# Ordering of the edge-MLP table PT against the x rows beneath it: zeroing of the last block, copy of the high halves, and waits on the park of x

A Trainium2 kernel in raw Bass, reviewed for correctness before it was run.

## The reference

~~~python
import numpy as np
import jax
import jax.numpy as jnp
def _softmax(x, axis=-1):
    return jax.nn.softmax(x, axis=axis)
def _gelu(x):
    return jax.nn.gelu(x, approximate=True)
def _silu(x):
    return jax.nn.silu(x)
def _sigmoid(x):
    return jax.nn.sigmoid(x)
def _layernorm(x, axis=-1, eps=1e-05):
    m = jnp.mean(x, axis=axis, keepdims=True)
    v = jnp.var(x, axis=axis, keepdims=True)
    return (x - m) / jnp.sqrt(v + eps)
def _scatter_add(tgt, idx, src, axis=0):
    return tgt.at[idx].add(src)
def _segment_sum(src, seg, n):
    return jax.ops.segment_sum(src, seg, n)
kernel_name = 'mk_gnn_preln_d4_gnn_r32_3507f9'
def setup_inputs(seed: int=0):
    np.random.seed(seed)
    _w = jnp.asarray
    def _rec_inputs():
        import jax
        import jax.numpy as jnp
        _gk = jax.random.key(seed)
        x = -0.0002117 + 1 * jax.random.normal(jax.random.fold_in(_gk, 1), (3125, 256), jnp.float32)
        src = jax.random.randint(jax.random.fold_in(_gk, 2), (50000,), 0, 3125, jnp.int32)
        dst = jax.random.randint(jax.random.fold_in(_gk, 3), (50000,), 0, 3125, jnp.int32)
        _o = jnp.argsort(dst, stable=True)
        src = src[_o]
        dst = dst[_o]
        edge_weight = jax.random.uniform(jax.random.fold_in(_gk, 13), (50000,), jnp.float32, 0.0, 0.999998)
        edge_weight_n2 = jax.random.uniform(jax.random.fold_in(_gk, 14), (50000,), jnp.float32, 0.0, 0.999998)
        return (x, src, dst, edge_weight, edge_weight_n2)
    x, src, dst, edge_weight, edge_weight_n2 = _rec_inputs()
    def _L0_gnn_setup():
        import jax, jax.numpy as jnp
        import numpy as np
        N = 3125
        D = 256
        E = 9375
        BN_EPS = 1e-05
        def _batchnorm(x, gamma, beta):
            mean = jnp.mean(x, axis=0)
            var = jnp.var(x, axis=0)
            return (x - mean) * jax.lax.rsqrt(var + BN_EPS) * gamma + beta
        key = jax.random.key(seed)
        ks = jax.random.split(key, 8)
        h = jax.random.normal(ks[0], (N, D), dtype=jnp.float32)
        edge_index = jax.random.randint(ks[1], (2, E), 0, N, dtype=jnp.int64)
        W1 = jax.random.normal(ks[2], (D, 2 * D), dtype=jnp.float32) / np.sqrt(D)
        b1 = jnp.zeros((2 * D,), dtype=jnp.float32)
        g1 = jnp.ones((2 * D,), dtype=jnp.float32)
        bt1 = jnp.zeros((2 * D,), dtype=jnp.float32)
        W2 = jax.random.normal(ks[3], (2 * D, D), dtype=jnp.float32) / np.sqrt(2 * D)
        b2 = jnp.zeros((D,), dtype=jnp.float32)
        g2 = jnp.ones((D,), dtype=jnp.float32)
        bt2 = jnp.zeros((D,), dtype=jnp.float32)
        eps_gin = jnp.zeros((), dtype=jnp.float32)
        return {'h': h, 'edge_index': edge_index, 'W1': W1, 'b1': b1, 'g1': g1, 'bt1': bt1, 'W2': W2, 'b2': b2, 'g2': g2, 'bt2': bt2, 'eps_gin': eps_gin}
    _L0_gnn_all = _L0_gnn_setup()
    _L0_gnn_in = {k: v for k, v in _L0_gnn_all.items() if k in ('W1', 'b1', 'g1', 'bt1', 'W2', 'b2', 'g2', 'bt2', 'eps_gin')}
    del _L0_gnn_all
    def _L1_gnn_setup():
        import jax, jax.numpy as jnp
        import numpy as np
        N_NODES = 3125
        N_EDGES = 25000
        DIM = 256
        EPS = 1e-05
        key = jax.random.key(seed)
        ks = jax.random.split(key, 12)
        H = DIM
        s = 1.0 / np.sqrt(H)
        s2 = 1.0 / np.sqrt(2 * H)
        return {'feat': jax.random.normal(ks[0], (N_NODES, DIM), dtype=jnp.float32), 'src': jax.random.randint(ks[1], (N_EDGES,), 0, N_NODES, dtype=jnp.int32), 'dst': jax.random.randint(ks[2], (N_EDGES,), 0, N_NODES, dtype=jnp.int32), 'iw': jax.random.uniform(ks[3], (N_EDGES,), dtype=jnp.float32), 'ow': jax.random.uniform(ks[4], (N_EDGES,), dtype=jnp.float32), 'gamma': jnp.ones((DIM,), jnp.float32), 'beta': jnp.zeros((DIM,), jnp.float32), 'W_in': jax.random.uniform(ks[5], (H, H), jnp.float32, -s, s), 'b_in': jax.random.uniform(ks[6], (H,), jnp.float32, -s, s), 'W_out': jax.random.uniform(ks[7], (H, H), jnp.float32, -s, s), 'b_out': jax.random.uniform(ks[8], (H,), jnp.float32, -s, s), 'W_x2i': jax.random.uniform(ks[9], (2 * H, 2 * H), jnp.float32, -s2, s2), 'b_x2i': jax.random.uniform(ks[10], (2 * H,), jnp.float32, -s2, s2), 'W_h2h': jax.random.uniform(ks[11], (H, 2 * H), jnp.float32, -s, s)}
    _L1_gnn_all = _L1_gnn_setup()
    _L1_gnn_in = {k: v for k, v in _L1_gnn_all.items() if k in ('gamma', 'beta', 'W_in', 'b_in', 'W_out', 'b_out', 'W_x2i', 'b_x2i', 'W_h2h')}
    del _L1_gnn_all
    def _L2_gnn_setup():
        import jax, jax.numpy as jnp
        import numpy as np
        N = 3125
        E = 100000
        DI = 256
        DO = 256
        BN_EPS = 1e-05
        def _bn_relu(h, gamma, beta):
            mean = jnp.mean(h, axis=0)
            var = jnp.var(h, axis=0)
            hn = (h - mean) * jax.lax.rsqrt(var + BN_EPS)
            return jax.nn.relu(hn * gamma + beta)
        key = jax.random.key(seed)
        ks = jax.random.split(key, 6)
        x = jax.random.normal(ks[0], (N, DI), dtype=jnp.float32)
        edge_row = jax.random.randint(ks[1], (E,), 0, N, dtype=jnp.int32)
        edge_col = jax.random.randint(ks[2], (E,), 0, N, dtype=jnp.int32)
        edge_vals = jnp.ones((E,), dtype=jnp.float32)
        eps = jnp.zeros((1,), dtype=jnp.float32)
        W1 = jax.random.normal(ks[3], (DI, DO), dtype=jnp.float32) * 0.05
        b1 = jnp.zeros((DO,), dtype=jnp.float32)
        g1 = jnp.ones((DO,), dtype=jnp.float32)
        be1 = jnp.zeros((DO,), dtype=jnp.float32)
        W2 = jax.random.normal(ks[4], (DO, DO), dtype=jnp.float32) * 0.05
        b2 = jnp.zeros((DO,), dtype=jnp.float32)
        g2 = jnp.ones((DO,), dtype=jnp.float32)
        be2 = jnp.zeros((DO,), dtype=jnp.float32)
        return {'x': x, 'edge_row': edge_row, 'edge_col': edge_col, 'edge_vals': edge_vals, 'eps': eps, 'W1': W1, 'b1': b1, 'g1': g1, 'be1': be1, 'W2': W2, 'b2': b2, 'g2': g2, 'be2': be2}
    _L2_gnn_all = _L2_gnn_setup()
    _L2_gnn_in = {k: v for k, v in _L2_gnn_all.items() if k in ('eps', 'W1', 'b1', 'g1', 'be1', 'W2', 'b2', 'g2', 'be2')}
    del _L2_gnn_all
    def _L3_gnn_setup():
        import jax, jax.numpy as jnp
        import numpy as np
        N_NODES = 512
        D_FEAT = 256
        N_EDGES = 8192
        HIDDEN = 512
        D_OUT = 256
        key = jax.random.key(seed)
        ks = jax.random.split(key, 5)
        x = jax.random.normal(ks[0], (N_NODES, D_FEAT), dtype=jnp.float32)
        W1 = jax.random.normal(ks[1], (2 * D_FEAT, HIDDEN), dtype=jnp.float32) * (1.0 / np.sqrt(2 * D_FEAT))
        b1 = jnp.zeros((HIDDEN,), dtype=jnp.float32)
        W2 = jax.random.normal(ks[2], (HIDDEN, D_OUT), dtype=jnp.float32) * (1.0 / np.sqrt(HIDDEN))
        b2 = jnp.zeros((D_OUT,), dtype=jnp.float32)
        nn_index = jax.random.randint(ks[3], (2, N_EDGES), 0, N_NODES, dtype=jnp.int64)
        return {'x': x, 'W1': W1, 'b1': b1, 'W2': W2, 'b2': b2, 'nn_index': nn_index, 'k': 16}
    _L3_gnn_all = _L3_gnn_setup()
    _L3_gnn_in = {k: v for k, v in _L3_gnn_all.items() if k in ('W1', 'b1', 'W2', 'b2')}
    del _L3_gnn_all
    return {'x': x, 'src': src, 'dst': dst, 'edge_weight': edge_weight, 'edge_weight_n2': edge_weight_n2, 'L0_gnn_W1': _L0_gnn_in['W1'], 'L0_gnn_b1': _L0_gnn_in['b1'], 'L0_gnn_g1': _L0_gnn_in['g1'], 'L0_gnn_bt1': _L0_gnn_in['bt1'], 'L0_gnn_W2': _L0_gnn_in['W2'], 'L0_gnn_b2': _L0_gnn_in['b2'], 'L0_gnn_g2': _L0_gnn_in['g2'], 'L0_gnn_bt2': _L0_gnn_in['bt2'], 'L0_gnn_eps_gin': _L0_gnn_in['eps_gin'], 'L1_gnn_gamma': _L1_gnn_in['gamma'], 'L1_gnn_beta': _L1_gnn_in['beta'], 'L1_gnn_W_in': _L1_gnn_in['W_in'], 'L1_gnn_b_in': _L1_gnn_in['b_in'], 'L1_gnn_W_out': _L1_gnn_in['W_out'], 'L1_gnn_b_out': _L1_gnn_in['b_out'], 'L1_gnn_W_x2i': _L1_gnn_in['W_x2i'], 'L1_gnn_b_x2i': _L1_gnn_in['b_x2i'], 'L1_gnn_W_h2h': _L1_gnn_in['W_h2h'], 'L2_gnn_eps': _L2_gnn_in['eps'], 'L2_gnn_W1': _L2_gnn_in['W1'], 'L2_gnn_b1': _L2_gnn_in['b1'], 'L2_gnn_g1': _L2_gnn_in['g1'], 'L2_gnn_be1': _L2_gnn_in['be1'], 'L2_gnn_W2': _L2_gnn_in['W2'], 'L2_gnn_b2': _L2_gnn_in['b2'], 'L2_gnn_g2': _L2_gnn_in['g2'], 'L2_gnn_be2': _L2_gnn_in['be2'], 'L3_gnn_W1': _L3_gnn_in['W1'], 'L3_gnn_b1': _L3_gnn_in['b1'], 'L3_gnn_W2': _L3_gnn_in['W2'], 'L3_gnn_b2': _L3_gnn_in['b2']}
def reference(x, src, dst, edge_weight, edge_weight_n2, L0_gnn_W1, L0_gnn_b1, L0_gnn_g1, L0_gnn_bt1, L0_gnn_W2, L0_gnn_b2, L0_gnn_g2, L0_gnn_bt2, L0_gnn_eps_gin, L1_gnn_gamma, L1_gnn_beta, L1_gnn_W_in, L1_gnn_b_in, L1_gnn_W_out, L1_gnn_b_out, L1_gnn_W_x2i, L1_gnn_b_x2i, L1_gnn_W_h2h, L2_gnn_eps, L2_gnn_W1, L2_gnn_b1, L2_gnn_g1, L2_gnn_be1, L2_gnn_W2, L2_gnn_b2, L2_gnn_g2, L2_gnn_be2, L3_gnn_W1, L3_gnn_b1, L3_gnn_W2, L3_gnn_b2):
    import jax
    import jax.numpy as jnp
    def _L0_gnn_ref(h, edge_index, W1, b1, g1, bt1, W2, b2, g2, bt2, eps_gin):
        import jax, jax.numpy as jnp
        import numpy as np
        N = 3125
        D = 256
        E = 9375
        BN_EPS = 1e-05
        def _batchnorm(x, gamma, beta):
            mean = jnp.mean(x, axis=0)
            var = jnp.var(x, axis=0)
            return (x - mean) * jax.lax.rsqrt(var + BN_EPS) * gamma + beta
        src, dst = (edge_index[0], edge_index[1])
        agg = jax.ops.segment_sum(h[src], dst, num_segments=N)
        z = (1.0 + eps_gin) * h + agg
        t = jnp.dot(z, W1) + b1
        t = jax.nn.relu(_batchnorm(t, g1, bt1))
        conv_out = jnp.dot(t, W2) + b2
        out = jax.nn.relu(_batchnorm(conv_out + h, g2, bt2))
        return out
    def _L1_gnn_ref(feat, src, dst, iw, ow, gamma, beta, W_in, b_in, W_out, b_out, W_x2i, b_x2i, W_h2h):
        import jax, jax.numpy as jnp
        import numpy as np
        N_NODES = 3125
        N_EDGES = 25000
        DIM = 256
        EPS = 1e-05
        N = feat.shape[0]
        num_steps = 1
        mean = jnp.mean(feat, axis=0)
        var = jnp.var(feat, axis=0)
        h = (feat - mean) * jax.lax.rsqrt(var + EPS) * gamma + beta
        for _ in range(num_steps):
            feat_in = h @ W_in + b_in
            feat_out = h @ W_out + b_out
            a_in = jax.ops.segment_sum(feat_in[src] * iw[:, None], dst, num_segments=N)
            a_out = jax.ops.segment_sum(feat_out[dst] * ow[:, None], src, num_segments=N)
            a = jnp.concatenate((a_in, a_out), axis=1)
            xi = a @ W_x2i + b_x2i
            hh = h @ W_h2h
            i_i, i_n = jnp.split(xi, 2, axis=1)
            h_i, h_n = jnp.split(hh, 2, axis=1)
            input_gate = jax.nn.sigmoid(i_i + h_i)
            new_gate = jnp.tanh(i_n + h_n)
            h = new_gate + input_gate * (h - new_gate)
        return h
    def _L2_gnn_ref(x, edge_row, edge_col, edge_vals, eps, W1, b1, g1, be1, W2, b2, g2, be2):
        import jax, jax.numpy as jnp
        import numpy as np
        N = 3125
        E = 100000
        DI = 256
        DO = 256
        BN_EPS = 1e-05
        def _bn_relu(h, gamma, beta):
            mean = jnp.mean(h, axis=0)
            var = jnp.var(h, axis=0)
            hn = (h - mean) * jax.lax.rsqrt(var + BN_EPS)
            return jax.nn.relu(hn * gamma + beta)
        n = x.shape[0]
        msgs = edge_vals[:, None] * x[edge_col]
        agg = jax.ops.segment_sum(msgs, edge_row, num_segments=n)
        h = (1.0 + eps[0]) * x + agg
        h = _bn_relu(h @ W1 + b1, g1, be1)
        h = _bn_relu(h @ W2 + b2, g2, be2)
        return h
    def _L3_gnn_ref(x, W1, b1, W2, b2, nn_index, k):
        import jax, jax.numpy as jnp
        import numpy as np
        N_NODES = 512
        D_FEAT = 256
        N_EDGES = 8192
        HIDDEN = 512
        D_OUT = 256
        num_nodes = x.shape[0]
        src = nn_index[0]
        tgt = nn_index[1]
        x_i = x[tgt]
        x_j = x[src]
        feat = jnp.concatenate([x_i, x_j - x_i], axis=-1)
        h = jax.nn.relu(feat @ W1 + b1)
        msg = h @ W2 + b2
        out = jax.ops.segment_sum(msg, tgt, num_segments=num_nodes)
        deg = jax.ops.segment_sum(jnp.ones((msg.shape[0], 1), dtype=msg.dtype), tgt, num_segments=num_nodes)
        return out / (deg + 1e-08)
    edge_index = jnp.stack([src, dst])
    h = jnp.maximum(_layernorm(x, axis=-1), 0.0)
    x = x + _L0_gnn_ref(h, edge_index, L0_gnn_W1, L0_gnn_b1, L0_gnn_g1, L0_gnn_bt1, L0_gnn_W2, L0_gnn_b2, L0_gnn_g2, L0_gnn_bt2, L0_gnn_eps_gin)
    h = jnp.maximum(_layernorm(x, axis=-1), 0.0)
    x = x + _L1_gnn_ref(h, src, dst, edge_weight, edge_weight_n2, L1_gnn_gamma, L1_gnn_beta, L1_gnn_W_in, L1_gnn_b_in, L1_gnn_W_out, L1_gnn_b_out, L1_gnn_W_x2i, L1_gnn_b_x2i, L1_gnn_W_h2h)
    h = jnp.maximum(_layernorm(x, axis=-1), 0.0)
    x = x + _L2_gnn_ref(h, src, dst, edge_weight, L2_gnn_eps, L2_gnn_W1, L2_gnn_b1, L2_gnn_g1, L2_gnn_be1, L2_gnn_W2, L2_gnn_b2, L2_gnn_g2, L2_gnn_be2)
    h = jnp.maximum(_layernorm(x, axis=-1), 0.0)
    x = x + _L3_gnn_ref(h, L3_gnn_W1, L3_gnn_b1, L3_gnn_W2, L3_gnn_b2, edge_index, 16)
    return x
_drawn_inputs = setup_inputs
def setup_inputs(seed=0):
    import zlib
    import numpy as np
    out = dict(_drawn_inputs(seed))
    spreads = {'L0_gnn_b1': (0.0, 0.8),
     'L0_gnn_g1': (1.0, 0.2),
     'L0_gnn_bt1': (0.0, 0.272),
     'L0_gnn_b2': (0.0, 0.8),
     'L0_gnn_g2': (1.0, 0.2),
     'L0_gnn_bt2': (0.0, 0.1),
     'L1_gnn_gamma': (1.0, 0.2),
     'L1_gnn_beta': (0.0, 0.1),
     'L2_gnn_b1': (0.0, 0.8),
     'L2_gnn_g1': (1.0, 0.2),
     'L2_gnn_be1': (0.0, 0.289),
     'L2_gnn_b2': (0.0, 0.8),
     'L2_gnn_g2': (1.0, 0.2),
     'L2_gnn_be2': (0.0, 0.1),
     'L3_gnn_b1': (0.0, 0.283),
     'L3_gnn_b2': (0.0, 0.1)}
    factors = {'L1_gnn_b_x2i': 8.0}
    for name, (base, spread) in spreads.items():
        noise = np.random.default_rng([zlib.crc32(name.encode()), seed]).standard_normal(out[name].shape)
        drawn = base * np.exp(spread * noise) if base else spread * noise
        out[name] = jnp.asarray(drawn.astype(out[name].dtype))
    for name, factor in factors.items():
        out[name] = (out[name] * factor).astype(out[name].dtype)
    return out
~~~

## The kernel before

This version failed with a data race:

~~~text
RaceCondition: Single-core race (core 0)
READ(x) without proper synchronization with prior op WRITE(PT) which is DVE instruction #5765, but this READ is only synchronized with DVE instructions through #5764.
Prior Instruction I-6178 : DVE Memset wait:S[emptied7]>=35 out=[dt.float32@PT_set+24576:[[25600, 128], [1, 1024]]] mode=Const constant=0  update:S[last_clear]++1
Current Instruction I-6203 : DVE TensorScalarPtr out=[dt.float32@x_set+5376:[[6400, 128], [1, 256]]] in=[dt.float32@Wm_set+512:[[2048, 128], [1, 256]], dt.float32@full_col_set+21:[[25, 128], [1, 1]], dt.float32@x_set+5376:[[6400, 128], [1, 256]]] op0=AluOpType.mult reverse0=False op1=AluOpType.add reverse1=False apply_transpose=False is_tensor_scalar_addr=False is_scalar_tensor_tensor=True is_tensor_tensor_scan=False negate_second_output=False  update:S[x_full]++1
~~~

Parts that the change does not touch are left out, as marked.

~~~python
import concourse.bass as bass
from concourse import mybir
from contextlib import ExitStack
P = 128
N = 3125
D = 256
E = 50000
EP = 125
EC = E // EP
NB = -(-N // P)
LAST = N - (NB - 1) * P
NP = NB * P
SP_IT = 5
CH_IT = 2 * SP_IT
ITERS = -(-(E + NB * (P - 1)) // (P * CH_IT))
CHUNKS = ITERS * CH_IT
SB = 5
assert CH_IT % SB == 0 and EP * EC == E and CHUNKS % (2 * CH_IT) == 0 and CHUNKS % 4 == 0
LEAD = 2
HID = 512
W = 448
NT = -(-N // W)
LN_EPS = 1e-5
SC = 10
SIT = EC // (2 * SC)
NORM_AT = 4
SPLIT = 5
RING = 5
PIT = SIT - NORM_AT
ROUNDS = EC // (PIT * RING)
COLS = ROUNDS * RING
FIELDS = 7
PARTS = FIELDS - 2
assert PIT * COLS == EC
MID = N // 2
Q_FIRST = 16
PFS = 3
MKS = 2
BODY = 2 * CH_IT
PAIRS = CHUNKS // 2
Q4 = 4
GROUP = 5
UNIT = 160
UNITS = NP // UNIT
FOLD_AT = 8
TU = 3
GTILES = -(-UNITS // TU)
assert UNITS * UNIT == NP and 2 * UNITS < ITERS and 2 * UNIT <= 512 and TU * UNIT <= 512
def rows(t):
    return LAST if t == NB - 1 else P
def width(n):
    return min(W, N - n * W)
def cols(n):
    return slice(n * W, n * W + width(n))
def ended_by(n):
    return [t for t in range(NB) if (t * P + rows(t) - 1) // W == n]
def groups_by(n):
    return [g for g in range(NB // GROUP) if ((g + 1) * GROUP * P - 1) // (TU * UNIT) == n]
def units(n):
    return slice(n * TU, min((n + 1) * TU, UNITS))
def unit_cols(n):
    return slice(n * TU * UNIT, min((n + 1) * TU * UNIT, NP))
def gnn_kernel(nc, a, out):
    f32, bf16, f16, i32 = mybir.dt.float32, mybir.dt.bfloat16, mybir.dt.float16, mybir.dt.int32
    f32r = mybir.dt.float32r
    ALU, ACT, AX = mybir.AluOpType, mybir.ActivationFunctionType, mybir.AxisListType
    ds = bass.ds
    table = nc.dram_tensor("table", [N, D], f32).ap()
    qtable = nc.dram_tensor("qtable", [N, HID], f32).ap()
    xpark = nc.dram_tensor("xpark", [N, D], f32).ap()
    degrow = nc.dram_tensor("degrow", [1, N], f32).ap()
    loc_dram = nc.dram_tensor("loc_dram", [CHUNKS, P], bf16).ap()
    recs_dram = [nc.dram_tensor(f"recs_{k}", [P * CHUNKS, 4], f32).ap() for k in range(SPLIT)]
    ctx = ExitStack()
    with ctx:
        def sb(name, shape, dt):
            return ctx.enter_context(nc.sbuf_tensor(name, shape, dt))
        def sem(name):
            return ctx.enter_context(nc.semaphore(name))
        def sems(name, n):
            return [sem(f"{name}{k}") for k in range(n)]
        with ExitStack() as early:
            acc = early.enter_context(nc.sbuf_tensor("acc", [P, 2 * 3 * NP], f32))
            x = early.enter_context(nc.sbuf_tensor("x", [P, NB * D], f32))
            rec1 = early.enter_context(nc.sbuf_tensor("rec1", [P, CHUNKS, 4], f32))
        PT = sb("PT", [P, NB, 2, HID], f32r)
        ohT = sb("ohT", [P, CH_IT, P], f32r)
        rec1_rest = sb("rec1_rest", [P, 4 * CHUNKS - CH_IT * P], f32)
        PTf = PT[:, :, :, :].rearrange("p b r f -> p (b r f)")
        xt = x[:, :].rearrange("p (t f) -> p t f", t=NB)
        TTm = sb("TT", [P, N + NP], f32)
        TT = TTm[:, 0:2 * N].rearrange("p (k n) -> p k n", k=2)
        sums = [acc[:, o * 3 * NP:(o + 1) * 3 * NP].rearrange("p (k n) -> p k n", k=3) for o in range(2)]
        Hm = sb("H", [P, 4 * NP + 260], f32)
        H = Hm[:, 0:4 * NP].rearrange("p (k n) -> p k n", k=4)
        Tm = Hm[:, 0:NB * D].rearrange("p (t f) -> p t f", t=NB)
# ... lines 97 to 110 left out
        W2e = Wm[:, 1024:2048].rearrange("p (k n) -> p k n", k=4)
        b1bc = Wm[:, 0:HID]
        b2bc = Wm[:, HID:HID + D]
        oh = sb("oh", [P, CH_IT, P], f32)
        iota1 = sb("iota1", [P, P], f32)
# ... lines 116 to 151 left out
        part16 = TTm[0:EP, (5 + FIELDS) * EC:(5 + FIELDS) * EC + EC // 2].bitcast(bf16)
        r0 = g0 + CH_IT * D
        hi_ring = Hm[0:EP, r0:r0 + RING * CHUNKS // 2].bitcast(bf16).rearrange("p (s c) -> p s c", s=RING)
        r1 = r0 + RING * CHUNKS // 2
        src_ring = Hm[0:EP, r1:r1 + RING * P // 2].bitcast(f16).rearrange("p (s n) -> p s n", s=RING)
        r2 = r1 + RING * P // 2
        val_ring = Hm[0:EP, r2:r2 + RING * 4 * P // 2].bitcast(bf16).rearrange("p (s v n) -> p s v n", s=RING, v=4)
        r3 = r2 + RING * 4 * P // 2
        zero16 = Hm[0:EP, r3:r3 + CHUNKS // 2].bitcast(bf16)
        r4 = r3 + CHUNKS // 2
        iota_hi = Hm[0:EP, r4:r4 + CHUNKS // 2].bitcast(f16)
        r5 = r4 + CHUNKS // 2
        iota_lo = Hm[0:EP, r5:r5 + P // 2].bitcast(f16)
        r6 = r5 + P // 2
        held = Hm[0:EP, r6:r6 + COLS * FIELDS].rearrange("p (h c r) -> p h c r", h=ROUNDS, r=FIELDS)
        r7 = r6 + COLS * FIELDS
        lo_ring = Hm[0:EP, r7:r7 + RING * P // 2].bitcast(bf16).rearrange("p (s n) -> p s n", s=RING)
        assert r7 + RING * P // 2 <= 4 * NP + 260
        zeros = Hm[:, 8 * EC:8 * EC + 4 * CHUNKS]
        tri = Hm[0:EP, 8 * EC + 4 * CHUNKS:8 * EC + 4 * CHUNKS + EP]
        ends0 = 8 * EC + 4 * CHUNKS + 2 * P
        cstart = Hm[:, ends0:ends0 + CHUNKS]
        lt0 = ends0 + CHUNKS
        ends_ge = Hm[0:NB - 1, lt0:lt0 + CHUNKS]
        srt0 = lt0 + CHUNKS
        srt = Hm[:, srt0:srt0 + 5 * NB].rearrange("p (k b) -> p k b", b=NB)
        srti = Hm[:, srt0 + 5 * NB:srt0 + 6 * NB].bitcast(i32)
        ends_col = Hm[0:NB - 1, srt0 + 6 * NB:srt0 + 6 * NB + 1]
        sst_idx = oh[0:EP, 0:1, 0:2 * SC].bitcast(i32).rearrange("p a c -> p (a c)")
        sst_rec = oh[0:EP, 1:3, :].rearrange("p a c -> p (a c)")[:, 0:2 * SC * 4].rearrange(
            "p (c r) -> p c r", r=4)
        part = [acc[:, 3 * NP + k * 4 * CHUNKS:3 * NP + (k + 1) * 4 * CHUNKS].rearrange("p (c r) -> p c r", r=4)
                for k in range(SPLIT - 1)]
        gate01 = Hm[:, 0:2 * NP].rearrange("p (u f n) -> p u f n", f=2, n=UNIT)
        gate23 = sums[0][:, 0:2, :].rearrange("p f (u n) -> p u f n", n=UNIT)
        TTu = [TTm[:, k * N:k * N + NP] for k in range(2)]
        WT = [Hm[:, q * 512:(q + 1) * 512].rearrange("p (m n) -> p m n", m=2) for q in range(2)]
        fold = [Wm[:, q * 1024:(q + 1) * 1024].rearrange("p (k n) -> p k n", k=2) for q in range(2)]
        fold_row = [w[0:1, :, :].rearrange("p k n -> p (k n)") for w in (Win, Wout)]
        U = sums[0]
        hbuf = TTm[:, 0:CH_IT * HID].rearrange("p (c f) -> p c f", c=CH_IT)
        row_of = CH_IT * P // 2
        loc_row = [m[:, at:at + row_of].bitcast(bf16) for m, at in ((TTm, CH_IT * HID), (Wm, 0))]
        assert CH_IT * HID + row_of <= N + NP
        pf = [rec1[:, :, :].rearrange("p c r -> p (c r)")[:, q * HID:(q + 1) * HID] for q in range(PFS)]
        top = [oh[:, :, :].rearrange("p c n -> p (c n)")[:, q * HID:(q + 1) * HID] for q in range(MKS)]
        qst = rowsbuf.rearrange("p c f -> p (c f)").rearrange("p (q f) -> p q f", f=HID)
        QS = 5
        LQ = CHUNKS // Q4
        locs = Hm[0:LQ, 0:CHUNKS * P // LQ // 2].bitcast(bf16).rearrange("p (q n) -> p q n", q=Q4)
        VCOL, at = {}, 0
        for name, n in (("L0_gnn_b1", 4), ("L0_gnn_g1", 4), ("L0_gnn_bt1", 4), ("L0_gnn_b2", 2),
                        ("L0_gnn_g2", 2), ("L0_gnn_bt2", 2), ("L1_gnn_gamma", 2), ("L1_gnn_beta", 2),
                        ("L1_gnn_b_in", 2), ("L1_gnn_b_out", 2), ("L1_gnn_b_x2i", 4),
                        ("L2_gnn_b1", 2), ("L2_gnn_g1", 2), ("L2_gnn_be1", 2), ("L2_gnn_b2", 2),
                        ("L2_gnn_g2", 2), ("L2_gnn_be2", 2), ("L3_gnn_b2", 2)):
            VCOL[name] = (at, n)
            at += n
        eps_col = {0: at, 2: at + 1}
        NVEC = len(VCOL) + 2
        def v(name, k=None):
            o, n = VCOL[name]
            return vec[:, o:o + n] if k is None else vec[:, o + k:o + k + 1]
        psum = ctx.enter_context(nc.psum_tensor("psum", [P, 8 * 512], f32))
        ps = [psum[:, b * 512:(b + 1) * 512] for b in range(8)]
        def spread_banks(g):
            return psum[:, (4 + 2 * (g % 2)) * 512:(6 + 2 * (g % 2)) * 512].rearrange("p (c f) -> p c f", c=2)
        def hidden_bank(c):
            return ps[c % 4]
        def sum_bank(c):
            return ps[c % SB][:, :]
        CONSTS = 13
        edges_loaded = sem("edges_loaded")
        x_loaded = sem("x_loaded")
        vec_loaded = sem("vec_loaded")
        w_loaded = sems("w_loaded", 4)
        b1_loaded = sem("b1_loaded")
        consts = sem("consts")
        stages_begun = sem("stages_begun")
        zero_filled = sem("zero_filled")
        held_ready = sem("held_ready")
        lo_made = sem("lo_made")
        made = sem("made")
        weighed = sem("weighed")
        used = sem("used")
        placed = sem("placed")
        rec0_ready = sem("rec0_ready")
        vstep = sem("vstep")
        totals_ready = sem("totals_ready")
        ends_ready = sem("ends_ready")
        order_ready = sem("order_ready")
        sc_staged = sems("sc_staged", 2)
        sc_done = sems("sc_done", SPLIT)
        merged = sem("merged")
        rec_loaded = sem("rec_loaded")
        filled = sems("filled", 8)
        emptied = sems("emptied", 8)
        ln_var = sem("ln_var")
        ln_ready = sem("ln_ready")
        std_ready = sem("std_ready")
        normed = sem("normed")
        tab_written = sem("tab_written")
        bn_var = sem("bn_var")
        bn_std = sem("bn_std")
        bn_ready = sem("bn_ready")
        act_ready = sem("act_ready")
        staged = sem("staged")
        landed = sems("landed", SP_IT)
        hot = sem("hot")
        summed = sem("summed")
        added = sem("added")
        sums_clear = sem("sums_clear")
        last_clear = sem("last_clear")
        z_ready = sem("z_ready")
        gates_begun = sem("gates_begun")
        gates_kept = sem("gates_kept")
        gates_ready = sem("gates_ready")
        u_ready = sem("u_ready")
        deg_stored = sem("deg_stored")
        rdeg_ready = sem("rdeg_ready")
        deg_loaded = sem("deg_loaded")
        parked = sem("parked")
        unparked = sem("unparked")
        q_stored = sems("q_stored", QS)
        wdiff = sem("wdiff")
        p_made = sem("p_made")
        p_top = sem("p_top")
        p_hi = sem("p_hi")
        p_ready = sem("p_ready")
        x_full = sem("x_full")
        locs_ready = sem("locs_ready")
        locs_stored = sem("locs_stored")
        row_loaded = sems("row_loaded", 2)
        staged4 = sem("staged4")
        turned = sem("turned")
        rose = sem("rose")
        near = sem("near")
        hot4 = sem("hot4")
        spread = sem("spread")
# ... lines 291 to 302 left out
        TG = [(g, min(4, NB - 4 * g)) for g in range(-(-NB // 4))]
# ... lines 304 to 326 left out
        def blocks_of(g):
            return range(4 * g, min(4 * g + 4, NB)) if g >= 0 else ()
        def wait_filled(eng, stage, k):
            b, c = jobs[stage][k]
            eng.wait_ge(filled[b], c)
            return ps[b]
        def wait_emptied(eng, stage, k):
            b, c = jobs[stage][k]
            eng.wait_ge(emptied[b], c)
        def bank(stage, k):
            return jobs[stage][k][0]
        def block_starts(eng, o, row, first, count):
            at = row * CH_IT + first
            return nc.values_load_multi_w_load_instructions(
                blk_tab[o][:, ds(at, count)], engines=[eng], min_val=0, max_val=(NB - 1) * P,
                skip_runtime_bounds_check_because="a count of blocks times their nodes")[1]
# ... lines 343 to 346 left out
        def ahead(i, j, d, last):
            if j + d < SP_IT:
                return i, j + d
            return None if last else (i + 1, j + d - SP_IT)
        PASSES = [(0, None, 0), (0, 1, 0), (1, 2, 1), (1, 1, 0), (0, None, 0)]
        ORDER = ["count1", "table1", "count0", "table0", "T0", "up0", "down0", "back0", "T1", "turn1", "fold1",
# ... lines 353 to 355 left out
        def _(sp):
            def edge_view(name):
                return a[name].rearrange("(p c) -> p c", p=EP)
            sp.dma_start(key_i[0], edge_view("dst")).then_inc(edges_loaded, 16)
            sp.dma_start(key_i[1], edge_view("src")).then_inc(edges_loaded, 16)
# ... lines 361 to 363 left out
            def tiles(dram):
                return (dram[0:nfull * P, :].rearrange("(t p) f -> p t f", p=P), dram[nfull * P:N, :])
            main, tail = tiles(a["x"])
            sp.dma_start(xt[:, 0:nfull, :], main).then_inc(x_loaded, 16)
# ... lines 368 to 421 left out
            sp.wait_ge(filled[b], c)
            for dst, name, n in ((b1bc, "L3_gnn_b1", HID), (b2bc, "L3_gnn_b2", D)):
                sp.dma_start(dst, a[name].rearrange("(o n) -> o n", o=1).to_broadcast([P, n])).then_inc(b1_loaded, 16)
            for t in range(NB):
# ... lines 426 to 428 left out
            main, tail = tiles(xpark)
            sp.dma_start(main, xt[:, 0:nfull, :]).then_inc(parked, 16)
            sp.dma_start(tail, xt[0:LAST, nfull, :]).then_inc(parked, 16)
            b, c = jobs["p3"][-1]
            sp.wait_ge(filled[b], c)
# ... lines 434 to 440 left out
            with sp.Fori(1, ITERS // 2) as i:
                for q in range(2):
                    sp.wait_ge(rose, i * CH_IT + q * SP_IT - SP_IT)
                    load_row(i * 2 + q, q)
            sp.wait_ge(parked, 32)
            sp.wait_ge(spread, PAIRS)
            sp.dma_start(xt[:, 0:nfull, :], main).then_inc(unparked, 16)
# ... lines 448 to 458 left out
        def _(pool):
# ... lines 460 to 508 left out
            def clear(which):
                nc.gpsimd.memset(acc[:, which * 3 * NP:(which + 1) * 3 * NP], 0.0).then_inc(sums_clear, 1)
            def all_filled(st):
                b, c = jobs[st][-1]
# ... lines 513 to 540 left out
            all_filled("p3")
            nc.gpsimd.memset(Hm[:, NB * D:4 * NP], 0.0).then_inc(sums_clear, 1)
            for q in range(QS):
                pool.wait_ge(q_stored[q], 16 * (NB // QS))
# ... lines 545 to 557 left out
        def _(act):
# ... lines 559 to 688 left out
                    nc.scalar.activation(fold[q][:, k, :], src[:, :], ACT.Copy,
                                         scale=bA[:, k:k + 1]).then_inc(emptied[bank("fold1", 3 * q + k)], 1)
                src = wait_filled(act, "fold1", 3 * q + 2)
                nc.scalar.copy(fold_row[q], src[0:1, :]).then_inc(emptied[bank("fold1", 3 * q + 2)], 1)
            src = wait_filled(act, "locs1", 0)
            nc.scalar.copy(locs.rearrange("p q n -> p (q n)"), src[0:LQ, :]).then_inc(emptied[bank("locs1", 0)], 1)
            act.wait_ge(emptied[bank("locs1", 0)], jobs["locs1"][0][1])
            act.sem_inc(locs_ready, 1)
            with act.Fori(ITERS + FOLD_AT + 3, 2 * ITERS) as i:
                stage_iteration(i, 1)
            act.wait_ge(locs_stored, 16)
            act.wait_ge(merged, SPLIT - 1)
            def keep_gates(u, half):
                act.wait_ge(gates_begun, 2 * u + half + 1)
                src = ps[5 + half][:, 0:2 * UNIT].rearrange("p (f n) -> p f n", f=2)
                if half == 0:
                    dst = gate01[:, ds(u, 1), :, :].rearrange("p u f n -> p (u f) n")
                else:
                    dst = sums[0][:, 0:2, ds(u * UNIT, UNIT)]
                nc.scalar.copy(dst, src).then_inc(gates_kept, 1)
            stage_iteration(2 * ITERS, 2)
            with act.Fori(0, UNITS) as u:
                for half in range(2):
                    for j in range(SP_IT):
                        stage_pair(u * 2 + (2 * ITERS + half + 1), 2, j)
                        if j == 0:
                            keep_gates(u, half)
            with act.Fori(2 * ITERS + 2 * UNITS + 1, 3 * ITERS) as i:
                stage_iteration(i, 2)
            for n in range(GTILES):
                for f in range(4):
                    wait_emptied(act, "gates1", 4 * n + f)
                    at = (gate01 if f < 2 else gate23)[:, units(n), f % 2, :]
                    last = nc.scalar.activation(at, at, ACT.Sigmoid if f < 2 else ACT.Tanh,
                                                bias=v("L1_gnn_b_x2i", f), scale=1.0)
                last.then_inc(gates_ready, 1)
                for g in groups_by(n - 2):
                    norm_group(2, g)
            for g in groups_by(GTILES - 2) + groups_by(GTILES - 1):
                norm_group(2, g)
            stage_first(3)
            take_transposes(2)
            stage_rest(3)
            take_products("up2", "L2_gnn_b1", H, 2)
            bn_deviation(4, 2)
            scale_tiles(H, 2, ACT.Relu)
            take_products("down2", "L2_gnn_b2", U, 2)
            bn_deviation(5, 2)
            scale_tiles(U, 2, ACT.Relu)
            norm_rows(3)
            def take_q(t):
                src = wait_filled(act, "q3", t)
                if t >= QS:
                    act.wait_ge(q_stored[t % QS], 16 * (t // QS))
                nc.scalar.copy(qst[0:rows(t), t % QS, :], src[0:rows(t), :]).then_inc(emptied[bank("q3", t)], 1)
            for g in range(len(TG) + 1):
                if g < len(TG):
                    take_transpose(3, g)
                for t in blocks_of(g - 1):
                    if t < Q_FIRST:
                        take_q(t)
            def stage_rows(i, q):
                sl = slice(q * CH_IT, (q + 1) * CH_IT)
                nc.scalar.activation(stg_loc[:, sl], recs[0][:, ds(i * CH_IT, CH_IT), 1], ACT.Copy, scale=-1.0)
                nc.scalar.copy(stg_row[:, sl], recs[0][:, ds(i * CH_IT, CH_IT), 0]).then_inc(staged4, 1)
            stage_rows(0, 0)
            stage_rows(1, 1)
            def p_part(t):
                act.wait_ge(p_top, t + 1)
                nc.scalar.copy(PT[0:rows(t), t, 0, :], top[t % MKS][0:rows(t), :]).then_inc(p_hi, 1)
            act.wait_ge(last_clear, 1)
            for t in range(NB):
                p_part(t)
                if Q_FIRST + t < NB:
                    take_q(Q_FIRST + t)
            def turn(I, g):
                q, j = g // SP_IT, g % SP_IT
                act.wait_ge(row_loaded[q], I * 16 + 16)
                act.wait_ge(spread, I * CH_IT + g + 1)
                t = ohT[:, 2 * j:2 * j + 2, :].rearrange("p c n -> p (c n)")
                nc.scalar.activation(t, loc_row[q][:, 2 * j * P:(2 * j + 2) * P], ACT.Abs, bias=node_col[:, 0:1],
                                     scale=1.0).then_inc(rose, 1)
                act.wait_ge(rose, I * CH_IT + g + 1)
                nc.scalar.activation(t, t.bitcast(f32), ACT.Relu, bias=ones[:, 0:1], scale=-1.0).then_inc(turned, 1)
            def hot(I, g):
                j = g % SP_IT
                act.wait_ge(summed, I * BODY + (4 * CHUNKS + 2 * g + 2))
                for c in (2 * j, 2 * j + 1):
                    col = g // SP_IT * CH_IT + c
                    last = nc.scalar.activation(oh[:, c, :], iota1[:, :], ACT.Abs, bias=stg_loc[:, col:col + 1], scale=1.0)
                last.then_inc(near, 1)
                act.wait_ge(near, I * CH_IT + g + 1)
                t = oh[:, 2 * j:2 * j + 2, :]
                nc.scalar.activation(t, t, ACT.Relu, bias=ones[:, 0:1], scale=-1.0).then_inc(hot4, 1)
            def relu(I, g):
                j = g % SP_IT
                act.wait_ge(joined, I * CH_IT + g + 3)
                t = hbuf[:, 2 * j:2 * j + 2, :]
                nc.scalar.activation(t, t, ACT.Relu).then_inc(relued, 1)
            act.wait_ge(p_ready, NB)
            for g in range(3):
                turn(0, g)
            hot(0, 0)
            hot(0, 1)
            relu(0, 0)
            def body4(I, last):
                for g in range(CH_IT):
                    for d, do in ((1, relu), (3, turn), (2, hot)):
                        if g + d < CH_IT:
                            do(I, g + d)
                        elif not last:
                            do(I + 1, g + d - CH_IT)
                    if not last and g == SP_IT:
                        stage_rows(I * 2 + 2, 0)
                if not last:
                    stage_rows(I * 2 + 3, 1)
            with act.Fori(0, ITERS // 2 - 1) as I:
                body4(I, False)
            body4(ITERS // 2 - 1, True)
            for n in range(NT):
                for f in range(2):
                    src = wait_filled(act, "down3", 2 * n + f)
                    b, c = jobs["down3"][2 * n + f]
                    nc.scalar.copy(U[:, f, cols(n)], src[:, 0:width(n)]).then_inc(emptied[b], 1)
                    act.wait_ge(emptied[b], c)
                    act.sem_inc(u_ready, 1)
        @block.vector
        def _(dve):
            nstep = [0]
            def link(ins):
                nstep[0] += 1
                ins.then_inc(vstep, 1)
                dve.wait_ge(vstep, nstep[0])
            V = nc.vector
            def sort(o):
                key, other = key_i[o], key_i[1 - o]
                link(V.tensor_scalar(ti, key, 7, None, ALU.arith_shift_right))
                link(V.tensor_copy(blkf, ti))
                link(V.tensor_scalar(ti2, key, 127, None, ALU.bitwise_and))
                if o == 1:
# ... lines 829 to 887 left out
            def ln_stats(g, back=None):
                stats = []
                for t in range(g * GROUP, (g + 1) * GROUP + 2):
# ... lines 891 to 899 left out
                    if g * GROUP <= t - 2:
                        r = rows(t - 2)
                        dve.wait_ge(vstep, stats[t - 2 - g * GROUP])
                        last = V.bn_aggr(lnmv[0:r, t - 2, :], lnst[0:r, (t - 2) % (2 * GROUP), :])
                return last
            def ln_scale(n, sl):
                dve.wait_ge(std_ready, n)
# ... lines 907 to 979 left out
            def stats_of_tile(st, src, nf, n):
                for f in range(nf):
                    wait_emptied(dve, st, n * nf + f)
                    last = V.bn_stats(bst[:, f, n, :], src[:, f, cols(n)])
                return last
            def stats_of(st, src, nf):
                for n in range(NT):
# ... lines 987 to 1015 left out
            V.memset(epst[:, :], LN_EPS)
            V.memset(TTm[:, 2 * N:N + NP], 0.0)
            V.memset(deg_col[:, :], 1.0)
            link(V.memset(lnmv[:, :, :], 1.0))
# ... lines 1020 to 1037 left out
            dve.wait_ge(sums_clear, 1)
            for k in range(SPLIT):
                dve.wait_ge(sc_done[k], 16 * (EC // SPLIT))
            sum_pass(0)
            gin_input(eps_col[0])
            stats_of("up0", H, 4)
            bn_scale(1, 4, "L0_gnn_g1", "L0_gnn_bt1")
            for n in range(NT):
                for f in range(2):
                    k = n * 2 + f
                    src = wait_filled(dve, "down0", k)
                    V.scalar_tensor_tensor(U[:, f, cols(n)], src[:, 0:width(n)], v("L0_gnn_b2", f), TT[:, f, cols(n)],
                                           ALU.add, ALU.add).then_inc(emptied[bank("down0", k)], 1)
                if n >= 1:
                    stats_of_tile("down0", U, 2, n - 1)
            link(stats_of_tile("down0", U, 2, NT - 1))
            bn_scale(2, 2, "L0_gnn_g2", "L0_gnn_bt2")
            layer_norm(1, "back0")
            take_transposes(1)
            dve.wait_ge(deg_loaded, 32)
            link(V.tensor_scalar(rdeg_col[:, :], deg_col[:, :], 1e-8, None, ALU.add))
            link(V.reciprocal(rdeg_col[:, :], rdeg_col[:, :]))
            V.tensor_tensor(full_col[:, :], deg_col[:, :], rdeg_col[:, :], ALU.mult).then_inc(rdeg_ready, 1)
            dve.wait_ge(sums_clear, 3)
            def node_stats(f):
                for n in range(NT):
                    last = V.bn_stats(bst[:, f, n, :], TT[:, f, cols(n)])
                link(last)
            sum_pass(1, [lambda: node_stats(0), lambda: node_stats(1),
                         lambda: bn_scale(3, 2, "L1_gnn_gamma", "L1_gnn_beta")])
            sum_pass(2)
            def sum_gates(n):
                for f in range(4):
                    src = wait_filled(dve, "gates1", 4 * n + f)
                    at = (gate01 if f < 2 else gate23)[:, units(n), f % 2, :]
                    V.tensor_tensor(at, at, src[:, 0:unit_cols(n).stop - unit_cols(n).start].rearrange(
                        "p (u n) -> p u n", n=UNIT), ALU.add).then_inc(emptied[bank("gates1", 4 * n + f)], 1)
            def finish(n):
                dve.wait_ge(gates_ready, n + 1)
                c = unit_cols(n)
                for k in range(2):
                    V.tensor_tensor(sums[1][:, k, c], TTu[k][:, c], sums[0][:, k, c], ALU.subtract).then_inc(vstep, 1)
                    nstep[0] += 1
                dve.wait_ge(vstep, nstep[0])
                t = sums[1][:, 0:2, c].rearrange("p f (u n) -> p u f n", n=UNIT)
                link(V.tensor_tensor(t, t, gate01[:, units(n), :, :], ALU.mult))
                V.tensor_tensor(sums[0][:, 0:2, c], sums[0][:, 0:2, c], sums[1][:, 0:2, c],
                                ALU.add).then_inc(u_ready, 1)
            for n in range(GTILES):
                sum_gates(n)
                for g in groups_by(n - 2):
                    ln_group(2, "back1", g)
                if n >= 1:
                    finish(n - 1)
            finish(GTILES - 1)
            for g in groups_by(GTILES - 2) + groups_by(GTILES - 1):
                ln_group(2, "back1", g)
            take_transposes(2)
            dve.wait_ge(sums_clear, 4)
            sum_pass(3)
            gin_input(eps_col[2])
            dve.wait_ge(w_loaded[3], 32)
            V.tensor_tensor(W1e[:, 0:2, :], W1e[:, 0:2, :], W1e[:, 2:4, :], ALU.subtract).then_inc(wdiff, 1)
            stats_of("up2", H, 2)
            bn_scale(4, 2, "L2_gnn_g1", "L2_gnn_be1")
            stats_of("down2", U, 2)
            bn_scale(5, 2, "L2_gnn_g2", "L2_gnn_be2")
            layer_norm(3, "back2")
            take_transposes(3)
            V.memset(PT[:, NB - 1, :, :].rearrange("p r f -> p (r f)").bitcast(f32), 0.0).then_inc(last_clear, 1)
            dve.wait_ge(b1_loaded, 32)
            dve.wait_ge(rdeg_ready, 1)
            dve.wait_ge(normed, 4 * NB)
            for t in range(NB):
                r = rows(t)
                V.scalar_tensor_tensor(xt[0:r, t, :], b2bc[0:r, :], full_col[0:r, t:t + 1], xt[0:r, t, :], ALU.mult,
                                       ALU.add).then_inc(x_full, 1)
            dve.wait_ge(merged, SPLIT - 1)
            for t in range(NB + 2):
                if t < NB:
                    r = rows(t)
                    src = wait_filled(dve, "p3", t)
                    if t >= PFS:
                        dve.wait_ge(p_ready, t - PFS + 1)
                    V.tensor_tensor(pf[t % PFS][0:r, :], src[0:r, :], b1bc[0:r, :],
                                    ALU.add).then_inc(emptied[bank("p3", t)], 1)
                if 1 <= t <= NB:
                    u = t - 1
                    r = rows(u)
                    wait_emptied(dve, "p3", u)
                    if u >= MKS:
                        dve.wait_ge(p_hi, u - MKS + 1)
                        dve.wait_ge(p_ready, u - MKS + 1)
                    V.tensor_scalar(top[u % MKS][0:r, :].bitcast(i32), pf[u % PFS][0:r, :].bitcast(i32), -4096, None,
                                    ALU.bitwise_and).then_inc(p_top, 1)
                if t >= 2:
                    u = t - 2
                    r = rows(u)
                    dve.wait_ge(p_top, u + 1)
                    if u * 2 * HID + 2 * HID > 2 * 3 * NP:
                        dve.wait_ge(parked, 32)
                    V.tensor_tensor(PT[0:r, u, 1, :], pf[u % PFS][0:r, :], top[u % MKS][0:r, :],
                                    ALU.subtract).then_inc(p_ready, 1)
            dve.wait_ge(sums_clear, 6)
            def join(I, g):
                j = g % SP_IT
                dve.wait_ge(landed[j], I * 64 + (32 * 4 * ITERS + 32 * (g // SP_IT) + 32))
                dve.wait_ge(spread, I * CH_IT + g + 3)
                t = hbuf[:, 2 * j:2 * j + 2, :]
                V.tensor_tensor(t, t, spread_banks(g), ALU.add).then_inc(joined, 1)
            def add_hidden(I, g, blocks):
                for c in (2 * g, 2 * g + 1):
                    dve.wait_ge(summed, I * BODY + (4 * CHUNKS + CH_IT + c + 1))
                    dve.wait_ge(added, I * BODY + (4 * CHUNKS + c + SB))
                    at = H[:, :, ds(blocks[c], P)]
                    V.tensor_tensor(at, at, hidden_bank(c).rearrange("p (k n) -> p k n", k=4), ALU.add).then_inc(added, 1)
            join(0, 0)
            def body4(I, last):
                blocks = block_starts(mybir.EngineType.DVE, 0, I * 2, 0, BODY)
                for g in range(CH_IT):
                    if g >= 1:
                        add_hidden(I, g - 1, blocks)
                    if g + 1 < CH_IT:
                        join(I, g + 1)
                    elif not last:
                        join(I + 1, 0)
                add_hidden(I, CH_IT - 1, blocks)
            with dve.Fori(0, ITERS // 2 - 1) as I:
                body4(I, False)
            body4(ITERS // 2 - 1, True)
            dve.wait_ge(added, 5 * CHUNKS + SB)
            def finish_rows(t):
                r = rows(t)
                src = wait_filled(dve, "back3", t)
                V.scalar_tensor_tensor(xt[0:r, t, :], src[0:r, 0:D], rdeg_col[0:r, t:t + 1], xt[0:r, t, :], ALU.mult,
                                       ALU.add).then_inc(emptied[bank("back3", t)], 1)
            dve.wait_ge(unparked, 32)
            for t in range(NB):
                finish_rows(t)
        @block.tensor
        def _(pe):
            mm = nc.tensor.matmul
            def take_bank(st, k):
                b, c = jobs[st][k]
                if c > 1:
                    pe.wait_ge(emptied[b], c - 1)
                return ps[b]
            def done(ins, st, k):
                ins.then_inc(filled[bank(st, k)], 1)
            def counts(o, turn):
                pe.wait_ge(totals_ready, turn)
                dst = take_bank(f"count{o}", 0)
                tot = srt[0:EP, 1, :]
                mm(dst[0:EP, 0:NB], tri, tot, start=True, stop=True)
                done(mm(dst[:, 32:32 + NB], ones[0:EP, :], tot, start=True, stop=True), f"count{o}", 0)
            def chunk_table(o, turn):
                pe.wait_ge(ends_ready, turn + 1)
                dst = take_bank(f"table{o}", 0)
                done(nc.tensor.transpose(dst[0:NB, 0:P], srt[:, 3, :], ident[:, :]), f"table{o}", 0)
                pe.wait_ge(ends_ready, turn + 2)
                dst = take_bank(f"table{o}", 1)
                done(mm(dst[0:64, 0:CHUNKS], ones[0:NB - 1, 0:64], ends_ge, start=True, stop=True), f"table{o}", 1)
            def transpose_group(layer, g):
                st, blocks = f"T{layer}", blocks_of(g)
                pe.wait_ge(normed, layer * NB + blocks[-1] + 1)
                for k in range(2):
                    dst = take_bank(st, 2 * g + k)
                    for t in blocks:
                        r = rows(t)
                        o = (t - 4 * g) * P
                        last = nc.tensor.transpose(dst[:, o:o + r], Tm[0:r, t, k * P:(k + 1) * P],
# ... lines 1209 to 1400 left out
            def spread_pair(I, g, blocks):
# ... lines 1402 to 1405 left out
                for k in range(2):
                    for part in range(2):
                        last = mm(dst[:, k, :], ohT[:, 2 * j + k, :], PTf[:, ds(blocks[k] * (2 * HID // P) + part * HID, HID)],
                                  start=(part == 0), stop=(part == 1))
                last.then_inc(spread, 1)
# ... lines 1411 to 1420 left out
            PEE = mybir.EngineType.PE
# ... lines 1422 to 1441 left out
_NAMES = ["x", "src", "dst", "edge_weight", "edge_weight_n2", "L0_gnn_W1", "L0_gnn_b1", "L0_gnn_g1", "L0_gnn_bt1",
# ... lines 1443 to 1446 left out
def kernel(**inputs):
# ... lines 1448 to 1453 left out
    for name in _NAMES:
# ... lines 1455 to 1458 left out
        aps[name] = nc.dram_tensor(f"in_{name}", arr.shape, mb.dt.from_np(arr.dtype), kind="ExternalInput").ap()
    out = nc.dram_tensor("out_x", (N, D), mb.dt.float32, kind="ExternalOutput").ap()
    gnn_kernel(nc, aps, out)
    r = run_bass_kernel_spmd(nc, [arrays], core_ids=[0])
    return r.results[0]["out_x"]
~~~

## The change

PT, which holds the layer-3 per-node products as two float32r parts, is laid over `acc` and `x`, so x is parked in DRAM while PT is live. The change moves the zeroing of PT's last, partly filled block from before the x updates into the PT loop, after `parked` has reached 32. ACT's copies of the high parts now wait for the park wherever a block lies over x, and both writers of the last block wait for its zeroing. One helper, `over_x`, gives DVE and ACT the same test.

~~~diff
--- before.py
+++ after.py
@@ -217,8 +217,10 @@
         def spread_banks(g):
             return psum[:, (4 + 2 * (g % 2)) * 512:(6 + 2 * (g % 2)) * 512].rearrange("p (c f) -> p c f", c=2)
         def hidden_bank(c):
             return ps[c % 4]
+        def over_x(t):
+            return (t + 1) * 2 * HID > 2 * 3 * NP
         def sum_bank(c):
             return ps[c % SB][:, :]
         CONSTS = 13
         edges_loaded = sem("edges_loaded")
@@ -754,10 +756,13 @@
             stage_rows(0, 0)
             stage_rows(1, 1)
             def p_part(t):
                 act.wait_ge(p_top, t + 1)
+                if over_x(t):
+                    act.wait_ge(parked, 32)
+                if t == NB - 1:
+                    act.wait_ge(last_clear, 1)
                 nc.scalar.copy(PT[0:rows(t), t, 0, :], top[t % MKS][0:rows(t), :]).then_inc(p_hi, 1)
-            act.wait_ge(last_clear, 1)
             for t in range(NB):
                 p_part(t)
                 if Q_FIRST + t < NB:
                     take_q(Q_FIRST + t)
@@ -1103,9 +1108,8 @@
             stats_of("down2", U, 2)
             bn_scale(5, 2, "L2_gnn_g2", "L2_gnn_be2")
             layer_norm(3, "back2")
             take_transposes(3)
-            V.memset(PT[:, NB - 1, :, :].rearrange("p r f -> p (r f)").bitcast(f32), 0.0).then_inc(last_clear, 1)
             dve.wait_ge(b1_loaded, 32)
             dve.wait_ge(rdeg_ready, 1)
             dve.wait_ge(normed, 4 * NB)
             for t in range(NB):
@@ -1113,8 +1117,11 @@
                 V.scalar_tensor_tensor(xt[0:r, t, :], b2bc[0:r, :], full_col[0:r, t:t + 1], xt[0:r, t, :], ALU.mult,
                                        ALU.add).then_inc(x_full, 1)
             dve.wait_ge(merged, SPLIT - 1)
             for t in range(NB + 2):
+                if t == NB - 2:
+                    dve.wait_ge(parked, 32)
+                    V.memset(PT[:, NB - 1, :, :].rearrange("p r f -> p (r f)").bitcast(f32), 0.0).then_inc(last_clear, 1)
                 if t < NB:
                     r = rows(t)
                     src = wait_filled(dve, "p3", t)
                     if t >= PFS:
@@ -1133,10 +1140,12 @@
                 if t >= 2:
                     u = t - 2
                     r = rows(u)
                     dve.wait_ge(p_top, u + 1)
-                    if u * 2 * HID + 2 * HID > 2 * 3 * NP:
+                    if over_x(u):
                         dve.wait_ge(parked, 32)
+                    if u == NB - 1:
+                        dve.wait_ge(last_clear, 1)
                     V.tensor_tensor(PT[0:r, u, 1, :], pf[u % PFS][0:r, :], top[u % MKS][0:r, :],
                                     ALU.subtract).then_inc(p_ready, 1)
             dve.wait_ge(sums_clear, 6)
             def join(I, g):
~~~

## The check

The check is the build for the chip, then a run in the instruction-level simulator with its race detector on. The run must end, and the outputs must be finite and agree with the reference within bounds. The ways it can end:

A. it passes
B. a data race: two accesses to the same memory (SBUF, PSUM or DRAM) that nothing orders, a PSUM bank conflict among them
C. a semaphore race: a wait that different increments can meet, or an increment or clear that is not ordered with a wait and can change what the wait sees
D. deadlock or hang: instructions wait on each other for ever, whether the build finds the cycle, the simulator stops, or the run times out
E. NaN or inf turns up in an output or on the way
F. wrong values: finite, but they differ from the reference by more than the check allows
G. a read of memory that was never written or still holds another tile's data, or an access out of bounds
H. the build refuses the kernel: no space, an operand or instruction that the hardware rules do not allow, or a check of the builder such as low-precision accumulation
I. the chip stops the program with an error

## The review, before the run

Layout. NB = 25 and NP = 3200, so `acc` has 19200 words, `x` 6400 and `PT` 25600. PT covers exactly acc plus x. `over_x(t)` holds when (t+1)·1024 > 19200, so for t ≥ 18. Block 24 is words 24576–25599, which is x words 5376–6399, tiles 21–24. That matches the reported race.

**The reported race.** The memset now follows every `x_full` update on DVE and `dve.wait_ge(parked, 32)`. Both park DMAs add 16, so 32 means both have read x. Safe, provided SP waits for `x_full` before parking (elided lines).

**ACT high parts.** `p_part(18..24)` now waits for `parked`. Blocks 0–17 lie over acc only and are ordered through `p_top`, which DVE raises after layer 2 is finished. Safe.

**Last block.** ACT at t = 24 and DVE at u = 24 both wait for `last_clear` ≥ 1, and the memset gives its single increment at t = 23. Rows 53–127 stay zero. Safe.

**Deadlock.** SP parks after its loop over the NB q rows. ACT takes q rows 16–24 after `p_part(0..8)`, none of which needs `parked`. DVE first blocks on `parked` at t = 20 (u = 18). `p_part(24)` needs `p_top` 25, which needs `p_hi` 23, so `p_part(22)`. No cycle in the visible code.

**pf and top rings.** Three pf slots are guarded by `p_ready` t−2. Two top slots are guarded by `p_hi` and `p_ready` u−1. ohT overlays pf, and `act.wait_ge(p_ready, NB)` precedes the first `turn`. Safe.

**PE reads of PT.** ACT's `turned` comes after all `p_part` copies and after `p_ready` NB. A spread that waits for `turned` therefore sees both parts and the memset.

**Return of x: least trust.** The other end of PT's life over x is unchanged: `sp.wait_ge(spread, PAIRS)` and then `sp.dma_start(xt[:, 0:nfull, :], main)`. PAIRS is 210, and each pair adds one to `spread`.

The other users show that `spread` does not count from zero. For pair G, `join` waits for `I * CH_IT + g + 3`, which is G+3. The first join needs 3 and the last needs 212. The first `turn` needs `spread` ≥ 1 before any pair can run.

For `join(G)` to mean "pair G is written" and still terminate, `spread` must start two ahead. A larger start would let DVE read PSUM early, and a smaller one would hang the last join. `relu` waits for `joined` at G+3 in the same style, and `add_hidden` carries a similar offset in `CH_IT + c + 1`. The final wait on `added` includes its offset (`5*CHUNKS + SB`), but the SP wait does not.

So 210 guarantees only 208 finished pairs. Pairs 208 and 209 (chunks 416–419) may still read PT. With 50000 edges, the 24 full blocks hold about 2048 each and need 16 or 17 chunks, and the last needs about 7, roughly 403 in all. The trailing chunks should carry block 24, whose PT words are x tiles 21–24. The first unpark DMA writes tiles 21–23 there.

Nothing orders that write against those PE reads, and `parked` says nothing about them. SP's earlier `rose` waits reach only 200. This should be reported as a read/write race between PT and x. The initial increment sits in elided code, so it is inferred from the waits.

**Also unseen.** `loc_row[1]` overlays `b1bc`, which DVE reads until `p3` tile 24. Its first load needs more than `filled` of p3, and those lines are elided.

**Numerics.** The mask −4096 clears 12 low bits and the remainder goes to part 1, so a one-hot product of two parts loses little. The bitcast memset already built before.

A 0.22, B 0.63, C 0.02, D 0.05, E 0.01, F 0.04, G 0.01, H 0.01, I 0.01
Forecast: B.

## The result

The version failed with a data race.

~~~text
RaceCondition: Single-core race (core 0)
READ(PT) without proper synchronization with prior op WRITE(x) that updates unparked to 16, but this READ only waited on unparked >= 0. The prior op is SDMA packets on HWDGE queue of SP (qSPDynamicHW) engines 0,1,2,3,4,5,6,7,8,9,10,11,12,13,14,15 (#139 on engine 0).
Prior Instruction I-243 :  SP DMACopy wait:S[spread]>=210 out=[dt.float32@x_set:[[6400, 128], [256, 24], [1, 256]]] in=[dt.float32@xpark_set:[[256, 128], [32768, 24], [1, 256]]] queue=qSPDynamicHW mode=Copy oob_is_err=True cce_op=AluOpType.bypass single_packet=False ant_dge_precooked=True  update:S[unparked]+=16
Current Instruction I-10321 :  PE Matmult out=[dt.float32@psum_set+2048:[[4096, 128], [1, 512]]] in=[dt.float32r@PT_set:R[PE_tmp_10319][[25600, 128], [1, 512]], dt.float32r@ohT_set+768:[[1280, 128], [1, 128]]] start_tensor_calc=True stop_tensor_calc=False tile_size=(128, 128) tile_position=(0, 0) 
~~~

## The repair

A later version passed the same check. Against the failing version:

~~~diff
--- before.py
+++ after.py
@@ -439,19 +439,19 @@
                     "(o n) -> o n", o=1).to_broadcast([P, CH_IT * P])).then_inc(row_loaded[q], 16)
             load_row(0, 0)
             sp.wait_ge(p_ready, NB)
             load_row(1, 1)
             with sp.Fori(1, ITERS // 2) as i:
                 for q in range(2):
                     sp.wait_ge(rose, i * CH_IT + q * SP_IT - SP_IT)
                     load_row(i * 2 + q, q)
             sp.wait_ge(parked, 32)
-            sp.wait_ge(spread, PAIRS)
+            sp.wait_ge(spread, PAIRS + 2)
             sp.dma_start(xt[:, 0:nfull, :], main).then_inc(unparked, 16)
             sp.dma_start(xt[0:LAST, nfull, :], tail).then_inc(unparked, 16)
             for gidx in range(NB // GROUP):
                 for t in range(gidx * GROUP, (gidx + 1) * GROUP):
                     wait_emptied(sp, "back3", t)
                 t0, t1 = gidx * GROUP, (gidx + 1) * GROUP
                 full = min(t1, nfull)
                 sp.dma_start(out[t0 * P:full * P, :].rearrange("(t p) f -> p t f", p=P),
                              xt[:, t0:full, :]).then_inc(out_stored, 16)
@@ -763,19 +763,20 @@
                     act.wait_ge(last_clear, 1)
                 nc.scalar.copy(PT[0:rows(t), t, 0, :], top[t % MKS][0:rows(t), :]).then_inc(p_hi, 1)
             for t in range(NB):
                 p_part(t)
                 if Q_FIRST + t < NB:
                     take_q(Q_FIRST + t)
             def turn(I, g):
                 q, j = g // SP_IT, g % SP_IT
                 act.wait_ge(row_loaded[q], I * 16 + 16)
-                act.wait_ge(spread, I * CH_IT + g + 1)
+                if not isinstance(I, int) or I * CH_IT + g >= SP_IT:
+                    act.wait_ge(spread, I * CH_IT + g - 2)
                 t = ohT[:, 2 * j:2 * j + 2, :].rearrange("p c n -> p (c n)")
                 nc.scalar.activation(t, loc_row[q][:, 2 * j * P:(2 * j + 2) * P], ACT.Abs, bias=node_col[:, 0:1],
                                      scale=1.0).then_inc(rose, 1)
                 act.wait_ge(rose, I * CH_IT + g + 1)
                 nc.scalar.activation(t, t.bitcast(f32), ACT.Relu, bias=ones[:, 0:1], scale=-1.0).then_inc(turned, 1)
             def hot(I, g):
                 j = g % SP_IT
                 act.wait_ge(summed, I * BODY + (4 * CHUNKS + 2 * g + 2))
                 for c in (2 * j, 2 * j + 1):
~~~

## Which parts matter

Each of these was run through the same check:

- only the part of the repair at lines 448 to 448 (from `sp.wait_ge(spread, PAIRS)`) of the failing version: passed the check
- only the part of the repair at lines 772 to 772 (from `act.wait_ge(spread, I * CH_IT + g + 1)`) of the failing version: failed with a data race, as before

## Why

The fault is `sp.wait_ge(spread, PAIRS)`, the wait that lets SP load x back over PT. The change did not touch this line. The version before stopped earlier, on the memset of PT, so this race had not been reached.

PT covers the words of `acc` (19200) and then those of `x` (6400). The first unpark DMA writes x words 0–6143, which are PT words 19200–25343. It must therefore follow the last matmul that reads PT.

ITERS is 42, so CHUNKS is 420 and PAIRS is 210. The message shows the wait as `wait:S[spread]>=210`. Each pair adds one to `spread` through `last.then_inc(spread, 1)`, which makes 210 increments.

The counter must also have at least two increments that belong to no pair. `join` waits for `I * CH_IT + g + 3`, and its last call (I = 20, g = 9) needs 212, which 210 pair increments alone cannot give. With two such increments raised before the pairs, the value 210 means that 208 pairs are finished, and pairs 208 and 209 may still be to come.

The message names the first of these:

- The matmul writes `psum_set+2048`, which is bank 4. That is `spread_banks(g)` with g even, at k = 0.
- It takes its one-hot from `ohT_set+768`, which is column block 6, so 2·j + k = 6 and j = 3.
- `start_tensor_calc=True stop_tensor_calc=False` marks part 0.
- In 0..9 the only even g with g % 5 = 3 is 8. With 208 pairs finished, the next is pair 208, which is g = 8 of the last trip, I = 20.

The tool adds that this read only waited on `unparked >= 0`. So the PE had not waited on `unparked` before it, and of the waits shown only SP's wait on `spread` was meant to hold the DMA behind the PE's last reads of PT.

The repair at line 448, `sp.wait_ge(spread, PAIRS + 2)`, removes the fault. Run alone, it passed. It cures the race: 212 arrives only with the completion of pair 209's last matmul, and the earlier matmuls have finished by then because the PE completes matmuls in program order (the Trainium skill, "PSUM — Partial Sum Buffer"). The second x DMA follows the same wait.

The repair at line 772, in `turn`, has nothing to do with the fault. Alone, it failed with a data race as before. The old wait `I * CH_IT + g + 1`, read with the offset of two, asks that pair G−2 be finished before `turn` of pair G = I·CH_IT + g rewrites its `ohT` slot. The ring has `SP_IT` = 5 slots, so only pair G−5 need be finished, which is `spread` ≥ G−2, the new value. The old wait was stricter than needed, not unsafe.

The lines the change did add (`over_x`, the moved memset, the waits on `parked` and `last_clear`) still stand in the version that passed. They drew no complaint there.

Two things are not settled. The place of the two extra increments is in lines left out; their number follows from the waits, the message and the passing run. The block that the reported matmul read is in a register, so the message does not give it.

## On a chip

The hazard is real on a chip: the code lets a DMA overwrite PT words that the PE may still have to read, and the Trainium skill ("Trainium Architecture — The Big Picture") says that engines synchronize only through semaphores and that unsynchronized concurrent access to the same memory is a real hazard. Whether the result would be wrong depends on how soon the DMA lands, which nothing shown decides, and on whether chunks 416–419 carry edges or only padding.

## The review in hindsight

The review forecast B and named the right line and mechanism. The deciding step was to leave the changed lines and look at the other end of PT's life over x, then to ask what value `spread` starts from. It used `join`'s `I * CH_IT + g + 3` from both sides: a smaller start would hang the last join at 212, and a larger one would let DVE read PSUM early. From that came "So 210 guarantees only 208 finished pairs", and the reported matmul is the first of pair 208.

It marked the start value as inferred, which was right. The estimate of about 403 used chunks, with block 24 in the trailing ones, remains unconfirmed because the message hides the block. The doubt about `loc_row[1]` is closed by lines that the repair prints: `sp.wait_ge(p_ready, NB)` stands before `load_row(1, 1)`.

## What to carry to other kernels

When a buffer is laid over another for part of a kernel, check both ends of the overlay: the change here repaired the entry, and the run then stopped at the exit. Before trusting a wait for "all" of something, find the value that the counter starts from, and compare the offsets that other waits on the same semaphore use. If the largest wait elsewhere exceeds the number of increments in the loop, either that wait hangs or there are other increments; where those come before the loop's, a wait for the bare loop count lets go early by their number.
